# A change to a kernel

A Trainium2 kernel in raw Bass. Each change is traced through the code before it is run; then its result is given, and at the end why.

## The inputs

From the reference program:

~~~python
kernel_name = 'mk_flamingo_gated_d1_seqx_r4_ba3ac8'
~~~

The reference program's inputs, by name, type and shape:

~~~text
x: float32 [32, 128, 512]
ctx_2048: float32 [32, 128, 512]
g_xattn: float32 [1]
g_ffn: float32 [1]
L0_xattn_Wq: float32 [128, 128]
L0_xattn_bq: float32 [128]
L0_xattn_Wk: float32 [128, 128]
L0_xattn_bk: float32 [128]
L0_xattn_Wv: float32 [128, 128]
L0_xattn_bv: float32 [128]
L0_ffn_rms_weight: float32 [512]
L0_ffn_router_w: float32 [512, 8]
L0_ffn_w_gate: float32 [8, 512, 256]
L0_ffn_w_up: float32 [8, 512, 256]
L0_ffn_w_down: float32 [8, 256, 512]
L0_ffn_sw_gate: float32 [512, 256]
L0_ffn_sw_up: float32 [512, 256]
L0_ffn_sw_down: float32 [256, 512]
~~~

## The kernel

This version passes the check below. Parts that the changes do not touch are left out, as marked.

~~~python
import struct
from contextlib import ExitStack
import concourse.bass as bass
from concourse import mybir
F32 = mybir.dt.float32
BF16 = mybir.dt.bfloat16
F32R = mybir.dt.float32r
ALU = mybir.AluOpType
ACT = mybir.ActivationFunctionType
I32 = mybir.dt.int32
AX_X = mybir.AxisListType.X
P = 128
HEADS = 8
DH = P // HEADS
L = 512
KT = L // P
LN_EPS = 1e-5
RMS_EPS = 1e-6
DMA = 16
HI, MID, LO = range(3)
LOW = 1
K_PARTS = (HI, MID, LO, HI, MID, HI)
Q_PARTS = (HI, HI, HI, MID, MID, LO)
def runs(parts):
    out = []
    for at, part in enumerate(parts):
        if out and part == out[-1][1] + out[-1][2]:
            out[-1][2] += 1
        else:
            out.append([at, part, 1])
    return out
READS = len(runs(K_PARTS)) + len(runs(Q_PARTS))
STACK = len(K_PARTS) * DH
SHIFTED = STACK + 2
STEPS = HEADS * KT
PROJECT_AT = {22: (3, 0), 26: (3, 1), 7: (2, 2)}
EVAC_AT = {23: (3, 0), 27: (3, 1), 8: (2, 2)}
HIGH_AT = (25, 29)
MAX_AT = (18, 2)
ROW_AT = (22, 6)
VALUES_LATE = 2
TURN_TOKENS_AT = 10
LOGITS_AT = 14
MOMENTS2_AT = 7
MOMENTS_AT = 27
RECIP_AT = 13
GROUP = 4
EXPERTS = 8
FF = 256
CHUNKS = L // P
IN_RING, OUT_RING = 5, 2
ARENA = 34112
W_ROWS = CHUNKS + FF // P
TWO_ONES = struct.unpack("f", struct.pack("I", 0x3F803F80))[0]
FIRST_BITS = 0x5F3759DF
X_AHEAD = 7
SLOTS = 4
IN_PLACE = SLOTS - 1
EARLY = 3
STAGE_AT = 15
LOADED = 2 * W_ROWS * DMA
CHUNK = 4
SPARES = 3
SPARE = SPARES * P
QUIET_AT = 20
SHARED_PARTS_AT = range(1, 19, 3)
FIRST_TOKENS_AT = 20
FIRST_JOB_AT = 26
EXP_SLOT = 26
COUNT_SLOT = 29
TAKEN = -3.0e38
class Arena:
    def __init__(self, tensor, start=0):
        self.tensor, self.at = tensor, start
    def take(self, words, dtype=F32):
        view = self.tensor[:, self.at:self.at + words]
        self.at += words
        return view if dtype == F32 else view.bitcast(dtype)
def build(nc, x_d, ctx_d, g_xattn_d, g_ffn_d, wq_d, bq_d, wk_d, bk_d, wv_d, bv_d, rms_d, router_d, w_d, out_d):
    B = x_d.shape[0]
    T = B * P
    NT = 2 * B + EXPERTS - 1
    es = ExitStack()
    with es:
        def sem(name):
            return es.enter_context(nc.semaphore(name))
        def sb(name, shape, dt=F32):
            return es.enter_context(nc.sbuf_tensor(name, shape, dt))
        def psum(name, shape, dt=F32):
            return es.enter_context(nc.psum_tensor(name, shape, dt))
        def dram(name, shape, dt):
            return nc.dram_tensor(name, shape, dt, kind="Internal").ap()
        xs = sb("xs", [P, B, L])
        with ExitStack() as tiles:
            tiles.enter_context(nc.sbuf_tensor("below_raw", [P, 2 * (SLOTS - 1), W_ROWS, L], F32))
            raw_expert = tiles.enter_context(nc.sbuf_tensor("raw_expert", [P, W_ROWS, L], F32))
            shared_hi = tiles.enter_context(nc.sbuf_tensor("shared_hi", [P, W_ROWS, L], F32R))
            tiles.enter_context(nc.sbuf_tensor("below_shared_lo", [P, ARENA - 2 * SLOTS * W_ROWS * L - W_ROWS * L], F32))
            shared_lo = tiles.enter_context(nc.sbuf_tensor("shared_lo", [P, W_ROWS, L], F32R))
        with ExitStack() as tiles:
            tiles.enter_context(nc.sbuf_tensor("below_early", [P, 2 * IN_PLACE - 2, W_ROWS, L], F32))
            early = [[tiles.enter_context(nc.sbuf_tensor(f"early_{part}{i}", [P, CHUNKS, P], F32R))
                      for part in ("hi", "lo")] for i in range(EARLY)]
            early_act_parts = [[tiles.enter_context(nc.sbuf_tensor(f"early_act_{part}{i}", [P, FF // P, P], F32R))
                                for part in ("hi", "lo")] for i in range(2)]
            early_act = [tiles.enter_context(nc.sbuf_tensor(f"early_act{i}", [P, FF], F32))[:] for i in range(2)]
        with ExitStack() as tiles:
            def under(name, shape, dt=F32R):
                return tiles.enter_context(nc.sbuf_tensor(name, shape, dt))
# ... lines 110 to 118 left out
        q_stack = [a.take(HEADS * L // 2, BF16).rearrange("p (h l) -> p h l", h=HEADS) for _ in range(3)]
        probs = [a.take(GROUP * L).rearrange("p (j l) -> p j l", j=GROUP) for _ in range(3)]
        k_stack = [a.take(HEADS * L // 2, BF16).rearrange("p (h l) -> p h l", h=HEADS) for _ in range(3)]
        v_ones = [a.take(KT * HEADS * 2 * DH).rearrange("p (t h e) -> p t h e", t=KT, h=HEADS) for _ in range(3)]
# ... lines 123 to 126 left out
        parts = [[a.take(L // 2, BF16) for _ in range(3)] for _ in range(2)]
# ... lines 128 to 151 left out
        C = CHUNK * EXPERTS
        N_CHUNKS = B // CHUNK
        REGION = B * P
        MAP_TILES = EXPERTS * B + EXPERTS - 1
        def by_token(v):
            return v.rearrange("p (t e) -> p t e", e=EXPERTS)
        def by_expert(v):
            return v.rearrange("p (e t) -> p e t", e=EXPERTS)
# ... lines 160 to 169 left out
        row_max = [sb(f"row_max{i}", [P, HEADS * KT]) for i in range(2)]
# ... lines 171 to 178 left out
        before = sb("before", [P, P], BF16)
# ... lines 180 to 186 left out
        base, region, le_e = (a.take(EXPERTS) for _ in range(3))
# ... lines 188 to 201 left out
        need_of = dead_stats.take(NT, I32)
        slot_of = dead_stats.take(NT, I32)
        slot_end = dead_stats.take(EXPERTS, I32)
        added_of = route[:, 0:NT].bitcast(I32)
        banks = [psum(f"bank{i}", [P, L]) for i in range(8)]
        E_BANKS, M_BANKS = 3, 3
        e_ps = banks[0:E_BANKS]
        m_ps = banks[E_BANKS:E_BANKS + M_BANKS]
        pv_ps, misc_ps = banks[6:8]
        parts_d = [[dram(f"parts_{n}{i}", (HEADS, 3, DH, L), BF16) for i in range(2)] for n in "kq"]
        pv_d = dram("pv_d", (HEADS, 2 * DH, L), F32)
        rden_d = dram("rden_d", (HEADS, L), F32)
        h_d = dram("h_d", (T + SPARE, L), F32)
        ht_d = dram("ht_d", (B, P, L), F32)
        map_d = dram("map_d", (MAP_TILES * P, 2), F32)
        split_d = dram("split_d", (EXPERTS - IN_PLACE, 2, P, W_ROWS, L), F32)
        s_first = sem("s_first")
        s_const = sem("s_const")
        s_setup = sem("s_setup")
        s_ones = sem("s_ones")
        s_x = [sem(f"s_xin{i}") for i in range(4)]
        s_ctx = [sem(f"s_ctx{i}") for i in range(2)]
        s_dve = sem("s_dve")
        s_rstd = sem("s_rstd")
        s_tanh = sem("s_tanh")
        s_gate = sem("s_gate")
        s_pool = sem("s_pool")
        s_xn = sem("s_xn")
        s_proj = sem("s_proj")
        s_evac = sem("s_evac")
        s_hi = sem("s_hi")
        s_part = sem("s_part")
        s_wr = [sem(f"s_wr{i}") for i in range(2)]
        s_rd = [sem(f"s_rd{i}") for i in range(3)]
        s_ms = sem("s_ms")
        s_mx = sem("s_mx")
# ... lines 238 to 273 left out
        s_iota = sem("s_iota")
# ... lines 275 to 297 left out
        G_PS = banks[4:6]
        Y_PS = banks[2:4]
        T_PS = banks[0:2]
        A_PS = banks[6]
        R_PS = banks[7]
        JOBS = B + NT
        def tokens_of(j):
            return early[j % EARLY] if j < B else h_parts[j % 2]
        def act_of(j):
            return early_act[j % 2] if j < B else routed_act[j % 2]
        def act_parts_of(j):
            return early_act_parts[j % 2] if j < B else act_parts[j % 2]
        def flat(v):
            return v[:].rearrange("p c n -> p (c n)")
        STAGED = [(e, r) for e in range(IN_PLACE, EXPERTS) for r in range(W_ROWS)]
        PLACED_JOBS = {0: range(7, 13), 13: range(20, 26), 26: range(B + 1, B + 7)}
        LOAD_AT = {j + r: (e, r) for e, j in enumerate(PLACED_JOBS) for r in range(W_ROWS)}
        SHARED_ROWS = {B - 5: (5,), B - 4: (4, 3), B - 3: (2, 1), B - 2: (0,)}
        PLACED_AT = {j: (e, r) for e, jobs in enumerate(PLACED_JOBS.values()) for r, j in enumerate(jobs)}
        CHOICES_AT = 10
        EXP_AT = 12
        COUNT_AT = 13
        PLACES_AT = 14
        TABLE_AT = 16
        MOMENTS_JOB = 6
        TURN_AT = 24
        n_const = 4
        TURNS = range(-3, B)
        ROUTER_JOBS = {0: B - 3, 4: B - 2, 9: B - 1}
        def is_b(b):
            return 0 <= b < B
        block = es.enter_context(nc.Block())
        def ones_rows(stack):
            return stack[STACK:SHIFTED, :, :].rearrange("p h l -> p (h l)").bitcast(F32)
        @block.sync
        def _(sp):
            def load(dst, src):
                sp.dma_start(dst, src).then_inc(s_const, DMA)
            def spare(rows):
                return rows.unsqueeze(1).broadcast_to([P, SPARES, L])
            def load_x(b):
                if b >= 4:
                    sp.wait_ge(s_rstd, b - 3)
                sp.dma_start(xs[:, b, :], x_d[b]).then_inc(s_x[b % 4], DMA)
            def load_ctx(b):
                if b >= 2:
                    sp.wait_ge(s_proj, 3 * (b - 2) + 3)
                sp.dma_start(ctx_in[b % 2], ctx_d[b]).then_inc(s_ctx[b % 2], DMA)
            def load_first(dst, src):
                sp.dma_start(dst, src).then_inc(s_first, DMA)
            load_ctx(0)
            load_first(wk[:], wk_d)
# ... lines 350 to 357 left out
            for b in range(1, X_AHEAD - 3):
                load_x(b)
            def write(b, n, part):
                if b >= 2 and part == HI:
                    sp.wait_ge(s_rd[(b - 2) % 3], READS * DMA * ((b - 2) // 3 + 1))
                if part == HI:
                    sp.wait_ge(s_hi, 2 * b + n + 1)
                else:
                    sp.wait_ge(s_part, 4 * b + 2 * n + part)
                sp.dma_start(parts_d[n][b % 2][:, part, :, :], parts[n][part]).then_inc(s_wr[n], DMA)
            def read(b, n):
                sp.wait_ge(s_wr[n], 3 * DMA * (b + 1))
                if b >= 3 and n == 0:
                    sp.wait_ge(s_es, STEPS * (b - 2))
                src = parts_d[n][b % 2]
                stack = (k_stack, q_stack)[n][b % 3]
                order = (K_PARTS, Q_PARTS)[n]
                for at, part, k in runs(order):
                    sp.dma_start(stack[at * DH:(at + k) * DH, :, :],
                                 src[:, part:part + k].rearrange("h t d l -> (t d) h l")
                                 ).then_inc(s_rd[b % 3], DMA)
            def store_values(b):
                sp.wait_ge(s_u, 2 * b + 2)
                sp.wait_ge(s_fin, 2 * DMA * b)
                sp.dma_start(pv_d.rearrange("(g h) e l -> (h e) g l", g=2), pv_sb).then_inc(s_w, DMA)
            def load_denominators(b):
                sp.wait_ge(s_w, DMA * (b + 1))
                if b:
                    sp.wait_ge(s_rc, b)
                sp.dma_start(den_c, pv_d[:, DH, :].rearrange("h (c w) -> h c w", c=DH)).then_inc(s_sc, DMA)
            def store_reciprocals(b):
                sp.wait_ge(s_rc, b + 1)
                sp.dma_start(rden_d, rden_c).then_inc(s_r, DMA)
            def load_values(b):
                sp.wait_ge(s_r, DMA * (b + 1))
                if b:
                    sp.wait_ge(s_x2, b)
                sp.dma_start(pv_rden, rden_d.unsqueeze(1).broadcast_to([HEADS, DH, L])).then_inc(s_fin, DMA)
                sp.dma_start(pv_num, pv_d[:, 0:DH, :]).then_inc(s_fin, DMA)
            def store_tokens(b):
                sp.wait_ge(s_h, b + 1)
                sp.dma_start(h_d[b * P:(b + 1) * P, :], tok).then_inc(s_hst, DMA)
                if b == 0:
                    sp.dma_start(h_d[T:T + SPARE, :].rearrange("(k p) l -> p k l", p=P), spare(tok)).then_inc(s_hst, DMA)
            def store_turned(b):
                sp.wait_ge(s_hf, b + 1)
                sp.dma_start(ht_d[b], tok_t).then_inc(s_hts, DMA)
            def load_staged(k):
                e, r = STAGED[k]
                if k:
                    sp.wait_ge(s_sl, k)
                sp.dma_start(staged_raw, w_d[1 + e, :, r, :]).then_inc(s_raw, DMA)
            def store_staged(k):
                e, r = STAGED[k]
                for part, done in enumerate((s_sh, s_sl)):
                    sp.wait_ge(done, k + 1)
                    sp.dma_start(split_d[e - IN_PLACE, part, :, r, :], staged[part][:].bitcast(F32)).then_inc(s_sst, DMA)
            def source(j):
                sp.wait_ge(s_hts, DMA * (j + 1))
                if j >= 2:
                    sp.wait_ge(s_hr, j - 1)
                sp.dma_start(h_t[j % 2], ht_d[j].rearrange("p n -> p n")).then_inc(s_src[j % 2], DMA)
            for i in TURNS:
# ... lines 421 to 453 left out
                for r in SHARED_ROWS.get(i, ()):
                    if r == 2:
                        sp.wait_ge(s_sst, 2 * DMA * len(STAGED))
                    sp.dma_start(w_shared[:, r, :], w_d[0, :, r, :]).then_inc(s_wsh, DMA)
                if i == B - 2:
# ... lines 459 to 468 left out
            def load_expert(e, r):
                if e and r == 0:
                    sp.wait_ge(s_wrt, W_ROWS * e)
                sp.dma_start(raw_expert[:, r, :], w_d[1 + e, :, r, :]).then_inc(s_praw, DMA)
            def replace_expert(e):
                if e == IN_PLACE:
                    sp.wait_ge(s_wrt, W_ROWS * IN_PLACE)
                    sp.wait_ge(s_eid, 1)
                    sp.wait_ge(s_sst, 2 * DMA * len(STAGED))
                else:
                    sp.wait_ge(s_wrt, W_ROWS * IN_PLACE + LOADED * (e - IN_PLACE))
# ... lines 480 to 517 left out
            for r in range(OUT_RING):
                sp.wait_ge(s_acc[r], DMA * len(range(r, NT, OUT_RING)))
        @block.gpsimd
        def _(pool):
            links = [0]
            def link(ins):
                links[0] += 1
                ins.then_inc(s_pool, 1)
                pool.wait_ge(s_pool, links[0])
# ... lines 527 to 529 left out
            def refine(r, b):
                for _ in range(3):
                    link(nc.gpsimd.tensor_scalar(newton[:], r, r, arg[:, b:b + 1], ALU.mult, ALU.mult))
                    link(nc.gpsimd.tensor_scalar(newton[:], newton[:], -0.5, 1.5, ALU.mult, ALU.add))
                    link(nc.gpsimd.tensor_tensor(r, r, newton[:], ALU.mult))
            def normalise(b):
                pool.wait_ge(s_rstd, b + 1)
                refine(rstd[:, b:b + 1], b)
                link(nc.gpsimd.tensor_scalar(nmr[:, b:b + 1], mv[:, b, 0:1], rstd[:, b:b + 1], -1.0,
                                             ALU.mult, ALU.mult))
                if b >= 2:
                    pool.wait_ge(s_proj, 3 * (b - 2) + 2)
                nc.gpsimd.tensor_scalar(xn[b % 2], xs[:, b, :], rstd[:, b:b + 1], nmr[:, b:b + 1],
                                        ALU.mult, ALU.add).then_inc(s_xn, 1)
            def split(b, n):
                pool.wait_ge(s_hi, 2 * b + n + 1)
                pool.wait_ge(s_part, 4 * b + 2 * n)
                pool.wait_ge(s_wr[n], 3 * DMA * b)
                hi, mid, lo = parts[n]
                nc.gpsimd.tensor_tensor(mid, proj[n], hi, ALU.subtract).then_inc(s_part, 1)
                link(nc.gpsimd.tensor_tensor(rest, proj[n], hi, ALU.subtract))
                pool.wait_ge(s_part, 4 * b + 2 * n + 1)
                nc.gpsimd.tensor_tensor(lo, rest, mid, ALU.subtract).then_inc(s_part, 1)
                pool.wait_ge(s_part, 4 * b + 2 * n + 2)
            def add_attention(b):
                pool.wait_ge(s_fin, 2 * DMA * (b + 1))
                if b == 0:
                    pool.wait_ge(s_gate, 1)
                link(nc.gpsimd.tensor_tensor(pv_num, pv_num, pv_rden, ALU.mult))
                link(nc.gpsimd.tensor_scalar(pv_num, pv_num, tgates[:, 0:1], tg_bv[:], ALU.mult, ALU.add))
                nc.gpsimd.tensor_tensor(xs[:, b, :], xs[:, b, :], pv_num, ALU.add).then_inc(s_x2, 1)
                pool.wait_ge(s_x2, b + 1)
            link(nc.gpsimd.memset(before[:], 0.0))
            nc.gpsimd.affine_select(out=before[:], in_=before[:], compare_op=ALU.is_gt, fill=-1.0, base=0,
                                    pattern=[[1, P]], channel_multiplier=-1).then_inc(s_setup, 1)
            nc.gpsimd.memset(ones[:], 1.0).then_inc(s_setup, 1)
            for out, pattern, base_value, cm in (
                    (slot_i, [[1, P]], T, 0),
# ... lines 568 to 572 left out
                    (slots[:, 0, :], [[P, B]], 0, 1)):
                nc.gpsimd.iota(out, pattern=pattern, base=base_value, channel_multiplier=cm).then_inc(s_iota, 1)
            def tokens(b):
                pool.wait_ge(s_guess, b + 1)
# ... lines 577 to 584 left out
                link(nc.gpsimd.tensor_scalar(tok, xs[:, b, :], r, nmr2[:, b:b + 1], ALU.mult, ALU.add))
                nc.gpsimd.tensor_tensor(tok, tok, w_rms, ALU.mult).then_inc(s_h, 1)
                pool.wait_ge(s_h, b + 1)
            def staged_low(k):
                pool.wait_ge(s_sh, k + 1)
                if k:
                    pool.wait_ge(s_sst, 2 * DMA * k)
                nc.gpsimd.tensor_tensor(staged[LOW][:], staged_raw, staged[HI][:].bitcast(F32), ALU.subtract
                                        ).then_inc(s_sl, 1)
            def scatter(b):
                if b == 0:
                    pool.wait_ge(s_map0, 3 * DMA)
                pool.wait_ge(s_slot, b // CHUNK + 1)
                for k in range(2):
                    nc.gpsimd.indirect_dma_start(
                        map_d, bass.IndirectOffsetOnAxis(ap=slots[:, k, b:b + 1], axis=0),
                        meta[:, k, b, :], None).then_inc(s_sc2, DMA)
            normalise(0)
            for v, k in zip(v_ones[1:], k_stack[1:]):
                link(nc.gpsimd.memset(v[:, :, :, DH:], 1.0))
                link(nc.gpsimd.memset(ones_rows(k), TWO_ONES))
            for i in TURNS:
                if is_b(i + 2) and i + 2 > 0:
                    split(i + 2, 1)
                if is_b(i + 4):
                    normalise(i + 4)
                if is_b(i - 2):
                    tokens(i - 2)
                if 0 <= i + 2 < len(STAGED):
                    staged_low(i + 2)
# ... lines 615 to 624 left out
            nc.gpsimd.iota(added_all.bitcast(I32), pattern=[[DMA, (NT + 1) // OUT_RING], [0, OUT_RING]], base=DMA,
                           channel_multiplier=0).then_inc(s_iota, 1)
            for b in range(B - 2 * CHUNK, B):
                scatter(b)
# ... lines 629 to 633 left out
            def gather(i):
                if i >= IN_RING:
                    pool.wait_ge(s_tr, B + i - IN_RING + 1)
                nc.gpsimd.indirect_dma_start(gathered[i % IN_RING], None, h_d,
                                             bass.IndirectOffsetOnAxis(ap=ids[:, i:i + 1], axis=0)
                                             ).then_inc(s_got[i % IN_RING], DMA)
            def add_to_output(i):
                if i > OUT_RING:
                    added = pool.value_load(added_of[0:1, i:i + 1], min_val=DMA, max_val=DMA * NT)
                pool.wait_ge(s_yrt, i + 1)
                if 1 <= i <= OUT_RING:
                    pool.wait_ge(s_acc[i - 1], DMA)
                elif i:
                    pool.wait_ge(s_acc[(i - 1) % OUT_RING], added)
                nc.gpsimd.indirect_dma_start(out_d, bass.IndirectOffsetOnAxis(ap=ids[:, i:i + 1], axis=0),
                                             y_sb[i % OUT_RING], None, compute_op=ALU.add
                                             ).then_inc(s_acc[i % OUT_RING], DMA)
# ... lines 651 to 663 left out
        def _(dve):
            links = [0]
            def link(ins):
                links[0] += 1
                ins.then_inc(s_dve, 1)
                dve.wait_ge(s_dve, links[0])
            def chain(*ops):
                for n, op in enumerate(ops):
                    if n:
                        dve.wait_ge(s_dve, done)
                        yield
                    ins = op()
                    if n < len(ops) - 1:
                        links[0] += 1
                        done = links[0]
                        ins.then_inc(s_dve, 1)
            def run(steps):
                for _ in steps:
                    pass
            def advance(steps, n):
                for _ in range(n):
                    next(steps)
            def first_value(r, b):
                half = half_i[:, b:b + 1]
                return (lambda: nc.vector.tensor_single_scalar(half, arg[:, b:b + 1].bitcast(I32), 1,
                                                               ALU.arith_shift_right),
                        lambda: nc.vector.tensor_scalar(r.bitcast(I32), half, -1.0, float(FIRST_BITS),
                                                        ALU.mult, ALU.add))
            def moments(b):
                dve.wait_ge(s_x[b % 4], DMA * (b // 4 + 1))
                shift, first = first_value(rstd[:, b:b + 1], b)
                return chain(lambda: nc.vector.bn_stats(stats[:, b, :], xs[:, b, :]),
                             lambda: nc.vector.bn_aggr(mv[:, b, :], stats[:, b, :]),
                             lambda: nc.vector.tensor_scalar_add(arg[:, b:b + 1], mv[:, b, 1:2], LN_EPS),
                             shift, lambda: first().then_inc(s_rstd, 1))
            def moments2(b):
                dve.wait_ge(s_x2, b + 1)
                shift, first = first_value(r2[:, b:b + 1], b)
                return chain(lambda: nc.vector.bn_stats(stats[:, b, :], xs[:, b, :]),
                             lambda: nc.vector.bn_aggr(mv2[:, b, :], stats[:, b, :]),
                             lambda: nc.vector.tensor_scalar(arg[:, b:b + 1], mv2[:, b, 1:2], 1.0 + RMS_EPS,
                                                             LN_EPS * RMS_EPS, ALU.mult, ALU.add),
                             shift, lambda: first().then_inc(s_guess, 1))
            def split_first(n):
                dve.wait_ge(s_hi, n + 1)
                if n:
                    dve.wait_ge(s_part, 2)
                hi, mid, lo = parts[n]
                nc.vector.tensor_tensor(mid, proj[n], hi, ALU.subtract).then_inc(s_part, 1)
                link(nc.vector.tensor_tensor(rest, proj[n], hi, ALU.subtract))
                dve.wait_ge(s_part, 2 * n + 1)
                nc.vector.tensor_tensor(lo, rest, mid, ALU.subtract).then_inc(s_part, 1)
            def take_logits(b):
                dve.wait_ge(s_lg, b + 1)
                if b == 0:
                    dve.wait_ge(s_map0, 3 * DMA)
                nc.vector.tensor_copy(logits[:, b * EXPERTS:(b + 1) * EXPERTS], misc_ps[:, 0:EXPERTS]
                                      ).then_inc(s_lc, 1)
            def invert(b):
                dve.wait_ge(s_sc, DMA * (b + 1))
                if b:
                    dve.wait_ge(s_r, DMA * b)
                nc.vector.reciprocal(rden_c, den_c).then_inc(s_rc, 1)
            def maximum(b, u):
                dve.wait_ge(s_ms, STEPS * b + u + 1)
                if u == 0 and b >= 2:
                    dve.wait_ge(s_mt, 2 * (b - 2) + 2)
                nc.vector.reduce_max(row_max[b % 2][:, u:u + 1], m_ps[(STEPS * b + u) % M_BANKS][:], AX_X).then_inc(s_mx, 1)
            def maxima_rows(b, half):
                n = GROUP * KT
                dve.wait_ge(s_mt, 2 * b + half + 1)
                if b:
                    dve.wait_ge(s_row[half], 2 * DMA * b)
                return chain(
                    lambda: nc.vector.tensor_scalar(m_rows[half][:, 0, :], misc_ps[0:n, 0:P], -1.0, None, ALU.mult),
                    lambda: nc.vector.scalar_tensor_tensor(m_rows[half][:, 1, :], misc_ps[0:n, 0:P], -1.0,
                                                           m_rows[half][:, 0, :], ALU.mult, ALU.subtract
                                                           ).then_inc(s_mr, 1))
            run(moments(0))
            split_first(0)
            nc.vector.memset(v_ones[0][:, :, :, DH:], 1.0).then_inc(s_ones, 1)
            split_first(1)
            run(moments(1))
            nc.vector.memset(ones_rows(k_stack[0]), TWO_ONES).then_inc(s_ones, 1)
            dve.wait_ge(s_tanh, 1)
            dve.wait_ge(s_first, 4 * DMA)
            nc.vector.tensor_tensor(tg_bv[:], tgates[:, 0:1], bias[:, 2:3], ALU.mult).then_inc(s_gate, 1)
            dve.wait_ge(s_iota, 7)
            for v in (rank, region, tile_p, tile_no[:]):
                link(nc.vector.tensor_copy(v, v.bitcast(I32)))
            link(nc.vector.tensor_copy(base, region))
            for k in range(2):
                link(nc.vector.tensor_copy(meta[:, k, :, 0], slots[:, 0, :]))
# ... lines 757 to 764 left out
            TT = nc.vector.tensor_tensor
            def each(v):
                return v.unsqueeze(2).broadcast_to([P, CHUNK, EXPERTS])
            def choose(k, p):
                return (lambda: nc.vector.reduce_max(top[:, k, :], by_token(p), AX_X),
                        lambda: TT(by_token(r_tmp), by_token(p), each(top[:, k, :]), ALU.is_equal),
                        lambda: TT(r_tmp, r_tmp, rank, ALU.mult),
                        lambda: nc.vector.reduce_max(top[:, 2, :], by_token(r_tmp), AX_X),
                        lambda: TT(by_token(pick[k]), by_token(rank), each(top[:, 2, :]), ALU.is_equal))
            def choices(c):
                own = logits[:, C * c:C * (c + 1)]
                dve.wait_ge(s_lc, CHUNK * (c + 1))
                return chain(
                    *choose(0, own),
                    lambda: nc.vector.scalar_tensor_tensor(left, pick[0], TAKEN, own, ALU.mult, ALU.add),
                    *choose(1, left),
                    lambda: TT(top[:, 3, :], top[:, 1, :], top[:, 0, :], ALU.subtract),
                    lambda: TT(by_expert(chosen[:]).rearrange("p e t -> p t e"), by_token(pick[0]), by_token(pick[1]),
                               ALU.add).then_inc(s_ch, 1))
            def take_counts(c):
                dve.wait_ge(s_cnt, c + 1)
                nc.vector.tensor_copy(counts, misc_ps[:, 0:2 * C]).then_inc(s_cc, 1)
            def places(c):
# ... lines 788 to 793 left out
                return chain(
# ... lines 795 to 805 left out
                    lambda: nc.vector.reduce_sum(top[:, 6, :], by_token(r_tmp), AX_X),
                    lambda: nc.vector.tensor_copy(slots[:, 1, at], top[:, 6, :]).then_inc(s_slot, 1))
            def shared_parts(r):
                dve.wait_ge(s_wsh, W_ROWS * DMA)
                if r == 0:
                    dve.wait_ge(s_part, 4 * B)
                return chain(
                    lambda: nc.vector.tensor_copy(shared_hi[:, r, :], w_shared[:, r, :]),
                    lambda: nc.vector.tensor_tensor(shared_lo[:, r, :], w_shared[:, r, :],
                                                    shared_hi[:, r, :].bitcast(F32), ALU.subtract).then_inc(s_wsp, 1))
            def first_tokens():
                hi, lo = (flat(v) for v in tokens_of(0))
                dve.wait_ge(s_src[0], DMA)
                dve.wait_ge(s_es, STEPS * (B - 1))
                return chain(lambda: nc.vector.tensor_copy(hi, h_t[0]),
                             lambda: nc.vector.tensor_tensor(lo, h_t[0], hi.bitcast(F32), ALU.subtract
                                                             ).then_inc(s_hr, 1))
# ... lines 823 to 854 left out
            def tile_table():
                dve.wait_ge(s_slot, N_CHUNKS)
                dve.wait_ge(s_iota, 8)
                link(nc.vector.tensor_copy(added_all, added_all.bitcast(I32)))
                shift = P.bit_length() - 1
# ... lines 860 to 887 left out
            def placed_low(e, r):
                dve.wait_ge(s_ph, W_ROWS * e + r + 1)
                nc.vector.tensor_tensor(w_ring[:, e, LOW, r, :], raw_expert[:, r, :], w_ring[:, e, HI, r, :].bitcast(F32),
                                        ALU.subtract).then_inc(s_wrt, 1)
            def tokens_low(j):
                hi, lo = (flat(v) for v in tokens_of(j))
                dve.wait_ge(s_hh, j)
                whole = h_t[j % 2] if j < B else T_PS[j % 2][:]
                nc.vector.tensor_tensor(lo, whole, hi.bitcast(F32), ALU.subtract).then_inc(s_hr, 1)
            def act_low(j):
                hi, lo = (flat(v) for v in act_parts_of(j))
                dve.wait_ge(s_at, j + 1)
                nc.vector.tensor_tensor(lo, A_PS[:, 0:FF], hi.bitcast(F32), ALU.subtract).then_inc(s_al, 1)
            def times_up(j):
                dve.wait_ge(s_si, j + 1)
                if j >= 2:
                    dve.wait_ge(s_ta, j - 1)
                nc.vector.tensor_tensor(act_of(j), hidden[j % 2], G_PS[j % 2][:, FF:2 * FF], ALU.mult).then_inc(s_a, 1)
            def add_shared(j):
                dve.wait_ge(s_dn, j + 1)
                nc.vector.scalar_tensor_tensor(xs[:, j, :], Y_PS[j % 2][:], tgates[:, 1:2], xs[:, j, :],
                                               ALU.mult, ALU.add).then_inc(s_ysh, 1)
# ... lines 910 to 951 left out
        def _(act_e):
# ... lines 953 to 966 left out
            def high_part(b, n):
                act_e.wait_ge(s_evac, 3 * b + n + 1)
                nc.scalar.copy(parts[n][HI], proj[n]).then_inc(s_hi, 1)
            def exponential(b, s):
                n = STEPS * b + s
                act_e.wait_ge(s_es, n + 1)
                group, j = divmod(n, GROUP)
                if j == 0 and group >= 3:
                    act_e.wait_ge(s_pv, group - 2)
                nc.scalar.activation(probs[group % 3][:, j, :], e_ps[n % E_BANKS][:], ACT.Exp,
                                     scale=float(DH) ** -0.5).then_inc(s_exp, 1)
            def take_values(b, g):
                act_e.wait_ge(s_pv, 8 * b + 4 * g + 4)
                if b:
                    act_e.wait_ge(s_w, DMA * b)
                nc.scalar.copy(pv_sb[:, g, :], pv_ps[:]).then_inc(s_u, 1)
            def take_turned(b):
                act_e.wait_ge(s_tr, b + 1)
                if b:
                    act_e.wait_ge(s_lg, b)
                    act_e.wait_ge(s_hts, DMA * b)
                nc.scalar.copy(tok_t.rearrange("p c n -> p (c n)"), misc_ps[:]).then_inc(s_hf, 1)
            def row(b, half):
                act_e.wait_ge(s_mr, 2 * b + half + 1)
                for n in range(2):
                    act_e.dma_start(q_stack[b % 3][STACK + n:STACK + n + 1, half * GROUP:(half + 1) * GROUP, :],
                                    m_rows[half][:, n, :]).then_inc(s_row[half], DMA)
            def staged_high(k):
                act_e.wait_ge(s_raw, DMA * (k + 1))
                if k:
                    act_e.wait_ge(s_sl, k)
                    act_e.wait_ge(s_sst, 2 * DMA * k)
                nc.scalar.copy(staged[HI][:], staged_raw).then_inc(s_sh, 1)
            def exponentials(c):
                act_e.wait_ge(s_ch, c + 1)
                nc.scalar.activation(top[:, 4, :], top[:, 3, :], ACT.Exp).then_inc(s_ex, 1)
# ... lines 1003 to 1028 left out
            def placed_high(e, r):
                if r == 0:
                    act_e.wait_ge(s_praw, DMA * W_ROWS * (e + 1))
                if e == IN_PLACE - 1:
                    act_e.wait_ge(s_dn, B)
                nc.scalar.copy(w_ring[:, e, HI, r, :], raw_expert[:, r, :]).then_inc(s_ph, 1)
            def silu(j):
                act_e.wait_ge(s_gu, j + 1)
                if j >= 2:
                    act_e.wait_ge(s_a, j - 1)
                nc.scalar.activation(hidden[j % 2], G_PS[j % 2][:, 0:FF], ACT.Silu).then_inc(s_si, 1)
            def weigh(i):
                j = B + i
                act_e.wait_ge(s_dn, j + 1)
                if i == 0:
                    act_e.wait_ge(s_ids, 1)
                if i == 0:
                    act_e.wait_ge(s_res[0], (min(B, IN_RING + OUT_RING) + 1) * DMA)
                if i >= OUT_RING:
                    act_e.wait_ge(s_acc[i % OUT_RING], DMA * (i // OUT_RING))
                nc.scalar.activation(y_sb[i % OUT_RING], Y_PS[j % 2][:], ACT.Copy, scale=wts[:, i:i + 1]).then_inc(s_yrt, 1)
            def take_act(j):
                act_e.wait_ge(s_ta, j + 1)
                if j >= 2:
                    act_e.wait_ge(s_dn, j - 1)
                nc.scalar.copy(flat(act_parts_of(j)[HI]), A_PS[:, 0:FF]).then_inc(s_at, 1)
            def take_tokens(j):
                if j < B:
                    act_e.wait_ge(s_src[j % 2], DMA * (j // 2 + 1))
                    whole = h_t[j % 2]
                    if j >= EARLY:
                        act_e.wait_ge(s_gu, j - EARLY + 1)
                else:
                    act_e.wait_ge(s_tr, j + 1)
                    whole = T_PS[j % 2][:]
                    if j >= B + 2:
                        act_e.wait_ge(s_gu, j - 1)
                nc.scalar.copy(flat(tokens_of(j)[HI]), whole).then_inc(s_hh, 1)
            for j in range(JOBS + 1):
                if j in ROUTER_JOBS:
# ... lines 1069 to 1082 left out
        def _(pe):
            misc_reader = [None]
            def take_misc(reader, count):
                if misc_reader[0]:
                    pe.wait_ge(*misc_reader[0])
                misc_reader[0] = (reader, count)
            def project(b, n):
# ... lines 1090 to 1098 left out
                if n < 2:
                    nc.tensor.matmul(misc_ps[:], (wk, wq)[n][:], ctx_in[b % 2] if n == 0 else xn[b % 2],
                                     start=True, stop=True).then_inc(s_proj, 1)
                    return
                for t in range(KT):
                    last = nc.tensor.matmul(misc_ps[:, t * P:(t + 1) * P], ctx_in[b % 2][:, t * P:(t + 1) * P], wv[:],
                                            start=True, stop=True)
                last.then_inc(s_proj, 1)
            def max_scores(b, u):
                h, qt = divmod(u, KT)
                n = STEPS * b + u
                if u == 0:
                    pe.wait_ge(s_rd[b % 3], READS * DMA * (b // 3 + 1))
                if n >= M_BANKS:
                    pe.wait_ge(s_mx, n - M_BANKS + 1)
                nc.tensor.matmul(m_ps[n % M_BANKS][:], q_stack[b % 3][0:STACK, h, qt * P:(qt + 1) * P],
                                 k_stack[b % 3][0:STACK, h, :], start=True, stop=True).then_inc(s_ms, 1)
            def turn_maxima(b, half):
                n = GROUP * KT
                if b == 0 and half == 0:
                    pe.wait_ge(s_setup, 1)
                pe.wait_ge(s_mx, STEPS * b + n * (half + 1))
                take_misc(s_mr, 2 * b + half + 1)
                nc.tensor.transpose(misc_ps[0:n, 0:P], row_max[b % 2][:, n * half:n * (half + 1)],
                                    ident[:]).then_inc(s_mt, 1)
            def exp_scores(b, s):
                g, kt, j = s // (GROUP * KT), s // GROUP % KT, s % GROUP
                h = GROUP * g + j
                n = STEPS * b + s
                if kt == 0 and j == 0:
                    pe.wait_ge(s_row[g], 2 * DMA * (b + 1))
                if n == 0:
                    pe.wait_ge(s_ones, 2)
                if n >= E_BANKS:
                    pe.wait_ge(s_exp, n - E_BANKS + 1)
                nc.tensor.matmul(e_ps[n % E_BANKS][:], k_stack[b % 3][0:SHIFTED, h, kt * P:(kt + 1) * P],
                                 q_stack[b % 3][0:SHIFTED, h, :], start=True, stop=True).then_inc(s_es, 1)
            def transpose_tile(out, src):
                for c in range(CHUNKS):
                    last = nc.tensor.transpose(out[:, c * P:(c + 1) * P], src[:, c * P:(c + 1) * P], ident[:])
                last.then_inc(s_tr, 1)
            def turn_tokens(b):
                take_misc(s_hf, b + 1)
                pe.wait_ge(s_h, b + 1)
                transpose_tile(misc_ps, tok)
            def router_logits(b):
                take_misc(s_lc, b + 1)
                for c in range(CHUNKS):
                    last = nc.tensor.matmul(misc_ps[:, 0:EXPERTS], tok_t[:, c, :], w_router[:, c, :],
                                            start=(c == 0), stop=(c == CHUNKS - 1))
                last.then_inc(s_lg, 1)
            def values(b, r):
                g, kt = divmod(r, KT)
                pair = 8 * b + r
                pe.wait_ge(s_exp, STEPS * b + GROUP * (r + 1))
                if r == 0:
                    pe.wait_ge(s_evac, 3 * b + 3)
                if kt == 0 and pair:
                    pe.wait_ge(s_u, pair // KT)
                for j in range(GROUP):
                    last = nc.tensor.matmul(pv_ps[2 * DH * j:2 * DH * (j + 1), :], v_ones[b % 3][:, kt, GROUP * g + j, :],
                                            probs[pair % 3][:, j, :], start=(kt == 0), stop=(kt == KT - 1))
                last.then_inc(s_pv, 1)
            def count_choices(c):
                take_misc(s_cc, c + 1)
                pe.wait_ge(s_ch, c + 1)
                if c == 0:
                    pe.wait_ge(s_setup, 3)
                nc.tensor.matmul(misc_ps[:, 0:C], before[:], chosen[:], start=True, stop=True)
                nc.tensor.matmul(misc_ps[:, C:2 * C], ones[:], chosen[:], start=True, stop=True).then_inc(s_cnt, 1)
            def turn_map():
                pe.wait_ge(s_map, DMA)
                for n in range(2):
                    last = nc.tensor.transpose(R_PS[:, n * P:n * P + NT], slot_map[0:NT, :, n], ident[0:NT, 0:NT])
                last.then_inc(s_mtr, 1)
            def tokens(i):
                pe.wait_ge(s_got[i % IN_RING], DMA * (i // IN_RING + 1))
                pe.wait_ge(s_hr, B + i - 1)
                transpose_tile(T_PS[i % 2], gathered[i % IN_RING])
            expert = {}
            def load_expert_of(j):
                if j == B:
                    pe.wait_ge(s_eid, 1)
                at = slice(j - B, j - B + 1)
                expert[j] = (pe.value_load(slot_of[0:1, at], min_val=0, max_val=SLOTS - 1),
                             pe.value_load(need_of[0:1, at], min_val=W_ROWS,
                                           max_val=W_ROWS * IN_PLACE + LOADED * (EXPERTS - IN_PLACE)))
            def routed_weights(j, part, row):
                return w_ring[:, bass.ds(expert[j][0], 1), part, row, :].rearrange("p e n -> p (e n)")
            def weights(j, part, row):
                return (shared_hi, shared_lo)[part][:, row, :] if j < B else routed_weights(j, part, row)
            def three_products(out, parts, j, first_row, chunks):
                hi, lo = parts
                for c in range(chunks):
                    for n, (v, part) in enumerate(((hi, 0), (hi, 1), (lo, 0))):
                        last = nc.tensor.matmul(out, v[:, c, :], weights(j, part, first_row + c),
                                                start=(c == 0 and n == 0), stop=(c == chunks - 1 and n == 2))
                return last
            def gate_up(j):
                pe.wait_ge(s_hr, j + 1)
                if j == 0:
                    pe.wait_ge(s_wsp, W_ROWS)
                    pe.wait_ge(s_mx, STEPS * B)
                if j >= B:
                    pe.wait_ge(s_wrt, expert[j][1])
                if j >= 2:
                    pe.wait_ge(s_a, j - 1)
                three_products(G_PS[j % 2][:], tokens_of(j), j, 0, CHUNKS).then_inc(s_gu, 1)
            def turn_act(j):
                pe.wait_ge(s_a, j + 1)
                if j:
                    pe.wait_ge(s_al, j)
                else:
                    pe.wait_ge(s_u, 2 * B)
                for f in range(FF // P):
                    last = nc.tensor.transpose(A_PS[:, f * P:(f + 1) * P], act_of(j)[:, f * P:(f + 1) * P], ident[:])
                last.then_inc(s_ta, 1)
            def down(j):
                pe.wait_ge(s_al, j + 1)
                if j == 0:
                    pe.wait_ge(s_exp, STEPS * B)
                if j >= 2:
                    if j - 2 < B:
                        pe.wait_ge(s_ysh, j - 1)
                    else:
                        pe.wait_ge(s_yrt, j - 1 - B)
                three_products(Y_PS[j % 2][:], act_parts_of(j), j, CHUNKS, FF // P).then_inc(s_dn, 1)
            for i in TURNS:
                for s in range(STEPS):
                    if is_b(i):
                        exp_scores(i, s)
                    if is_b(i + 1):
                        max_scores(i + 1, s)
                    if s % GROUP == VALUES_LATE:
                        if s < GROUP and is_b(i - 1):
                            values(i - 1, STEPS // GROUP - 1)
                        if s >= GROUP and is_b(i):
                            values(i, s // GROUP - 1)
                    if s == MAX_AT[1] and is_b(i):
                        turn_maxima(i, 1)
                    if s == MAX_AT[0] and is_b(i + 1):
# ... lines 1240 to 1270 left out
def kernel(**inputs):
# ... lines 1272 to 1274 left out
    def attention(name):
        return inputs["L0_xattn_" + name]
    def ffn(name):
        return inputs["L0_ffn_" + name]
# ... lines 1279 to 1292 left out
    tensors = [nc.dram_tensor(name, value.shape, mybir.dt.from_np(value.dtype), kind="ExternalInput").ap()
               for name, value in arrays.items()]
    tensors.append(nc.dram_tensor("out", (tokens + SPARE, L), F32, kind="ExternalOutput").ap())
# ... lines 1296 to 1299 left out
~~~

## The check

Each version is built for the chip and then run in the instruction-level simulator with its race detector on. The run must end, and the outputs must be finite and agree with the reference within bounds. A version can fail by a data race, a semaphore race, a deadlock, NaN or inf, wrong values, a read of memory that it has not written, or a refusal by the build. The simulator fills memory that was never written with NaN and refuses most reads of bytes that still belong to an earlier tile. The race detector takes semaphore waits and drains, with what follows from them, as order. Queue order serves between TensorE's matmuls and transposes, except in the row-tile case below; on another engine it does not order a compute instruction's write after an earlier compute instruction's read, whatever the distance. It also counts as data races, when nothing orders them, two engines on one PSUM bank and 32-partition quadrant, reads included; two matmuls from different row tiles of one tiling mode into one bank and quadrant; and two Pool instructions in which different Q7 cores both read or both write the same 16 partitions, the cores being counted from each operand's start partition. A wait on an engine's compute instruction covers its earlier compute instructions. Most reads of SBUF or PSUM bytes last written under another tensor's name are refused, padding included.

## Change 1, to the kernel above

~~~diff
--- before.py
+++ after.py
@@ -19,8 +19,9 @@
 DMA = 16
 HI, MID, LO = range(3)
 LOW = 1
-K_PARTS = (HI, MID, LO, HI, MID, HI)
-Q_PARTS = (HI, HI, HI, MID, MID, LO)
+STORED = ((LO, MID, HI), (HI, MID, LO))
+FIRST = ((MID, HI, HI), (HI, HI, MID))
+SECOND = ((LO, MID, HI), (HI, MID, LO))
 def runs(parts):
     out = []
     for at, part in enumerate(parts):
@@ -29,18 +30,21 @@
         else:
             out.append([at, part, 1])
     return out
-READS = len(runs(K_PARTS)) + len(runs(Q_PARTS))
-STACK = len(K_PARTS) * DH
-SHIFTED = STACK + 2
+def stored_runs(parts, n):
+    return runs([STORED[n].index(part) for part in parts[n]])
+READS = 2 * sum(len(stored_runs(parts, n)) for parts in (FIRST, SECOND) for n in range(2))
+STACK = 3 * DH
+LANE = P // 2
+SHIFTED = LANE + STACK
 STEPS = HEADS * KT
-PROJECT_AT = {22: (3, 0), 26: (3, 1), 7: (2, 2)}
-EVAC_AT = {23: (3, 0), 27: (3, 1), 8: (2, 2)}
-HIGH_AT = (25, 29)
+PROJECT_AT = {24: (3, 0), 28: (3, 1), 8: (2, 2)}
+EVAC_AT = {25: (3, 0), 29: (3, 1), 9: (2, 2)}
+HIGH_AT = (27, 31)
 MAX_AT = (18, 2)
 ROW_AT = (22, 6)
 VALUES_LATE = 2
-TURN_TOKENS_AT = 10
-LOGITS_AT = 14
+TURN_TOKENS_AT = 12
+LOGITS_AT = 16
 MOMENTS2_AT = 7
 MOMENTS_AT = 27
 RECIP_AT = 13
@@ -67,7 +71,7 @@
 FIRST_TOKENS_AT = 20
 FIRST_JOB_AT = 26
 EXP_SLOT = 26
-COUNT_SLOT = 29
+COUNT_SLOT = 30
 TAKEN = -3.0e38
 class Arena:
     def __init__(self, tensor, start=0):
@@ -208,7 +212,7 @@
         e_ps = banks[0:E_BANKS]
         m_ps = banks[E_BANKS:E_BANKS + M_BANKS]
         pv_ps, misc_ps = banks[6:8]
-        parts_d = [[dram(f"parts_{n}{i}", (HEADS, 3, DH, L), BF16) for i in range(2)] for n in "kq"]
+        parts_d = [[dram(f"parts_{n}{i}", (3, DH, HEADS, L), BF16) for i in range(2)] for n in "kq"]
         pv_d = dram("pv_d", (HEADS, 2 * DH, L), F32)
         rden_d = dram("rden_d", (HEADS, L), F32)
         h_d = dram("h_d", (T + SPARE, L), F32)
@@ -219,6 +223,7 @@
         s_const = sem("s_const")
         s_setup = sem("s_setup")
         s_ones = sem("s_ones")
+        s_blank = [sem(f"s_blank{i}") for i in range(3)]
         s_x = [sem(f"s_xin{i}") for i in range(4)]
         s_ctx = [sem(f"s_ctx{i}") for i in range(2)]
         s_dve = sem("s_dve")
@@ -327,8 +332,10 @@
         def is_b(b):
             return 0 <= b < B
         block = es.enter_context(nc.Block())
-        def ones_rows(stack):
-            return stack[STACK:SHIFTED, :, :].rearrange("p h l -> p (h l)").bitcast(F32)
+        def middle_rows(stack):
+            return stack[LANE // 2:LANE, :, :].rearrange("p h l -> p (h l)").bitcast(F32)
+        def lane(v, a):
+            return v.rearrange("p (g a j) l -> p a g (j l)", g=2, a=2)[:, a, :, :]
         @block.sync
         def _(sp):
             def load(dst, src):
@@ -364,18 +371,22 @@
                     sp.wait_ge(s_hi, 2 * b + n + 1)
                 else:
                     sp.wait_ge(s_part, 4 * b + 2 * n + part)
-                sp.dma_start(parts_d[n][b % 2][:, part, :, :], parts[n][part]).then_inc(s_wr[n], DMA)
+                sp.dma_start(parts_d[n][b % 2][STORED[n].index(part)].rearrange("d h l -> h d l"), parts[n][part]
+                             ).then_inc(s_wr[n], DMA)
             def read(b, n):
                 sp.wait_ge(s_wr[n], 3 * DMA * (b + 1))
                 if b >= 3 and n == 0:
                     sp.wait_ge(s_es, STEPS * (b - 2))
+                if b < 3 and n == 0:
+                    sp.wait_ge(s_blank[b], 2)
                 src = parts_d[n][b % 2]
                 stack = (k_stack, q_stack)[n][b % 3]
-                order = (K_PARTS, Q_PARTS)[n]
-                for at, part, k in runs(order):
-                    sp.dma_start(stack[at * DH:(at + k) * DH, :, :],
-                                 src[:, part:part + k].rearrange("h t d l -> (t d) h l")
-                                 ).then_inc(s_rd[b % 3], DMA)
+                for a in range(2):
+                    for row, parts_at in ((LANE * a, FIRST), (LANE * (1 - a), SECOND)):
+                        for at, part, k in stored_runs(parts_at, n):
+                            sp.dma_start(lane(stack[row + at * DH:row + (at + k) * DH, :, :], a),
+                                         lane(src[part:part + k].rearrange("t d h l -> (t d) h l"), a)
+                                         ).then_inc(s_rd[b % 3], DMA)
             def store_values(b):
                 sp.wait_ge(s_u, 2 * b + 2)
                 sp.wait_ge(s_fin, 2 * DMA * b)
@@ -599,10 +610,12 @@
                     nc.gpsimd.indirect_dma_start(
                         map_d, bass.IndirectOffsetOnAxis(ap=slots[:, k, b:b + 1], axis=0),
                         meta[:, k, b, :], None).then_inc(s_sc2, DMA)
+            for n in (1, 2):
+                nc.gpsimd.memset(middle_rows(q_stack[n]), 0.0).then_inc(s_blank[n], 1)
             normalise(0)
-            for v, k in zip(v_ones[1:], k_stack[1:]):
-                link(nc.gpsimd.memset(v[:, :, :, DH:], 1.0))
-                link(nc.gpsimd.memset(ones_rows(k), TWO_ONES))
+            for n in (1, 2):
+                link(nc.gpsimd.memset(v_ones[n][:, :, :, DH:], 1.0))
+                nc.gpsimd.memset(middle_rows(k_stack[n]), TWO_ONES).then_inc(s_blank[n], 1)
             for i in TURNS:
                 if is_b(i + 2) and i + 2 > 0:
                     split(i + 2, 1)
@@ -725,10 +738,13 @@
                     dve.wait_ge(s_r, DMA * b)
                 nc.vector.reciprocal(rden_c, den_c).then_inc(s_rc, 1)
             def maximum(b, u):
-                dve.wait_ge(s_ms, STEPS * b + u + 1)
+                if u % 2 == 0:
+                    dve.wait_ge(s_ms, STEPS * b + u + 2)
                 if u == 0 and b >= 2:
                     dve.wait_ge(s_mt, 2 * (b - 2) + 2)
-                nc.vector.reduce_max(row_max[b % 2][:, u:u + 1], m_ps[(STEPS * b + u) % M_BANKS][:], AX_X).then_inc(s_mx, 1)
+                half, w = divmod(u, GROUP * KT)
+                at = GROUP * KT * half + GROUP * KT // 2 * (w % 2) + w // 2
+                nc.vector.reduce_max(row_max[b % 2][:, at:at + 1], m_ps[(STEPS * b + u) % M_BANKS][:], AX_X).then_inc(s_mx, 1)
             def maxima_rows(b, half):
                 n = GROUP * KT
                 dve.wait_ge(s_mt, 2 * b + half + 1)
@@ -739,12 +755,13 @@
                     lambda: nc.vector.scalar_tensor_tensor(m_rows[half][:, 1, :], misc_ps[0:n, 0:P], -1.0,
                                                            m_rows[half][:, 0, :], ALU.mult, ALU.subtract
                                                            ).then_inc(s_mr, 1))
+            nc.vector.memset(middle_rows(q_stack[0]), 0.0).then_inc(s_blank[0], 1)
+            nc.vector.memset(middle_rows(k_stack[0]), TWO_ONES).then_inc(s_blank[0], 1)
+            nc.vector.memset(v_ones[0][:, :, :, DH:], 1.0).then_inc(s_ones, 1)
             run(moments(0))
             split_first(0)
-            nc.vector.memset(v_ones[0][:, :, :, DH:], 1.0).then_inc(s_ones, 1)
             split_first(1)
             run(moments(1))
-            nc.vector.memset(ones_rows(k_stack[0]), TWO_ONES).then_inc(s_ones, 1)
             dve.wait_ge(s_tanh, 1)
             dve.wait_ge(s_first, 4 * DMA)
             nc.vector.tensor_tensor(tg_bv[:], tgates[:, 0:1], bias[:, 2:3], ALU.mult).then_inc(s_gate, 1)
@@ -1105,14 +1122,17 @@
                                             start=True, stop=True)
                 last.then_inc(s_proj, 1)
             def max_scores(b, u):
-                h, qt = divmod(u, KT)
+                g, w = divmod(u // 2, GROUP * KT // 2)
+                j, qt = divmod(w, KT)
                 n = STEPS * b + u
                 if u == 0:
                     pe.wait_ge(s_rd[b % 3], READS * DMA * (b // 3 + 1))
-                if n >= M_BANKS:
-                    pe.wait_ge(s_mx, n - M_BANKS + 1)
-                nc.tensor.matmul(m_ps[n % M_BANKS][:], q_stack[b % 3][0:STACK, h, qt * P:(qt + 1) * P],
-                                 k_stack[b % 3][0:STACK, h, :], start=True, stop=True).then_inc(s_ms, 1)
+                if n + 1 >= M_BANKS:
+                    pe.wait_ge(s_mx, n + 1 - M_BANKS + 1)
+                for a in range(2):
+                    rows, h = slice(LANE * a, LANE * a + STACK), GROUP * g + 2 * a + j
+                    nc.tensor.matmul(m_ps[(n + a) % M_BANKS][:], q_stack[b % 3][rows, h, qt * P:(qt + 1) * P],
+                                     k_stack[b % 3][rows, h, :], start=True, stop=True).then_inc(s_ms, 1)
             def turn_maxima(b, half):
                 n = GROUP * KT
                 if b == 0 and half == 0:
@@ -1128,7 +1148,7 @@
                 if kt == 0 and j == 0:
                     pe.wait_ge(s_row[g], 2 * DMA * (b + 1))
                 if n == 0:
-                    pe.wait_ge(s_ones, 2)
+                    pe.wait_ge(s_ones, 1)
                 if n >= E_BANKS:
                     pe.wait_ge(s_exp, n - E_BANKS + 1)
                 nc.tensor.matmul(e_ps[n % E_BANKS][:], k_stack[b % 3][0:SHIFTED, h, kt * P:(kt + 1) * P],
@@ -1227,7 +1247,7 @@
                 for s in range(STEPS):
                     if is_b(i):
                         exp_scores(i, s)
-                    if is_b(i + 1):
+                    if s % 2 == 0 and is_b(i + 1):
                         max_scores(i + 1, s)
                     if s % GROUP == VALUES_LATE:
                         if s < GROUP and is_b(i - 1):
~~~

### Trace

1. Hunks in the diff's order.
- Constants: `STORED`, `FIRST`, `SECOND` replace the part orders; `READS` is recomputed; `STACK` = 48, `LANE` = 64, `SHIFTED` = 112; the schedule slots for project, evacuate, high part, token turn and logits move.
- `COUNT_SLOT` goes from 29 to 30.
- `parts_d` becomes (3, DH, HEADS, L).
- New semaphores `s_blank[0..2]`.
- `middle_rows` (partitions 32:64) replaces `ones_rows`; `lane` picks half of the heads.
- `write` and `read`: new DRAM views, a wait on `s_blank`, stack rows from 0 and from 64, `s_rd`.
- Pool: new memsets of `q_stack[1..2]`; the `k_stack[1..2]` memsets lose `link` and increment `s_blank`.
- `maximum`: waits on `s_ms` on even `u` only; new column `at` of `row_max`.
- VectorE: three memsets move to the head of the queue; `s_ones` keeps one increment.
- `max_scores`: two matmuls per call into `m_ps`, new `s_mx` wait.
- `exp_scores` waits for `s_ones` 1.
- `max_scores` is called on even `s`.

2. Does `READS` match the DMAs issued? For k the stored indices are LO 0, MID 1, HI 2: `FIRST` gives 1,2,2 (two runs), `SECOND` gives 0,1,2 (one run). For q, `FIRST` gives 0,0,1 (two runs), `SECOND` 0,1,2 (one run). The sum is 6, so `READS` = 12. Each `read(b, n)` issues 2 × 3 = 6 DMAs, 12 per batch. `max_scores` waits for 192 at b = 0 and 384 at b = 3, the full counts.

3. Are the products the same? As (k, q) pairs, `FIRST` is (MID,HI), (HI,HI), (HI,MID) and `SECOND` is (LO,HI), (MID,MID), (HI,LO): the six pairs of the old lists. `lane` splits h = 4g + 2a + j. Heads with a = 0 hold `FIRST` in rows 0:48 and `SECOND` in rows 64:112; heads with a = 1 hold the reverse. `exp_scores` sums rows 0:112 and gets all six for either. `write` puts partition 16h + d at `[stored index][d, h]` through "d h l -> h d l", and `read` takes `(t d) h l`; both sides of a run are (16k, 2, 1024) bf16, with no cast.

4. Who writes rows 48:64 before `exp_scores` reads them? The memsets cover rows 32:64 of all six stacks: ones in k, zeros in q. The DMAs then overwrite rows 32:48, after `sp.wait_ge(s_blank[b], 2)`, which is the whole count of each semaphore. That wait stands under `n == 0`; the call order of `read` is in lines left out. `row` now writes q rows 48 and 49, behind `s_mr`, `s_mt`, `s_mx`, `s_ms`, `s_rd` and so behind `s_blank`. Rows 50:64 add 1 × 0. No unwritten row is read.

5. The PSUM ring. The call at n writes banks n % 3 from rows 0:48 and (n + 1) % 3 from rows 64:112 of `m_ps`: two row tiles, two banks, and start partitions 0 and 64 are allowed tile positions.
- n = 0: banks 0, 1, no `s_mx` wait.
- n = 2: banks 2, 0, wait `s_mx` ≥ 1; reduction 0 has read bank 0, after `s_ms` ≥ 2.
- n = 4: banks 1, 2, wait ≥ 3, covering reductions 1 and 2.
- n = 30: banks 0, 1, wait ≥ 29, covering reductions 27 and 28.
Each bank changes row tile only across that semaphore chain. Reduction 1 reads bank 1 while the call at n = 2 writes banks 2 and 0, so VectorE and TensorE do not share a bank. An odd `u` follows the wait `s_ms` ≥ n + 2 of its even neighbour on the same queue.

6. The column `at`. For u = 1: half 0, at = 8, which is head 2, qt 0; TensorE wrote a = 1, h = 2, qt = 0 there. For u = 8: at = 4, head 1, qt 0; TensorE has w = 4, j = 1. For u = 31: at = 16 + 8 + 7 = 31, head 7, qt 3. The order h·4 + qt is kept. The maximum now comes from three products only; the same shift enters numerator and denominator and differs from the true maximum by low-order terms, so it cancels.

7. `s_ones`: one increment, one printed wait for 1. The ones in `k_stack[0]` reach TensorE through `s_blank[0]` and `s_rd[0]`. The linked `v_ones[n]` memset completes before the memset that brings `s_blank[n]` to 2. The VectorE memsets start at partition 32, span one quadrant and write fp32.

8. Neighbours of the new Pool instructions. `nc.gpsimd.memset(middle_rows(q_stack[n]), 0.0).then_inc(s_blank[n], 1)` starts at partition 32. Counted from that start, core 0 writes partitions 32 to 47 and core 1 writes 48 to 63. Earlier in the queue, `affine_select(out=before[:], ...)` writes a [P, P] tile from partition 0, where cores 2 and 3 write those same partitions. Is the pair ordered? The last Pool wait before them is the `link` on `memset(before[:], 0.0)`, which comes ahead of `affine_select`. That instruction increments `s_setup`, `memset(ones[:], 1.0)` does the same, the iotas increment `s_iota`, and Pool waits on none of these before the new memsets. The Trainium skill, GPSIMD Engine Reference, states that consecutive Pool instructions form no barrier between the cores: a core starts the next instruction once its own share is done. The check counts different cores writing the same 16 partitions as a data race. This pair meets that condition.

9. The same question on the other side. After the q memsets comes `normalise(0)`, whose only entry wait is `pool.wait_ge(s_rstd, 1)`; VectorE reaches that increment without waiting on `s_blank[1]` or `s_blank[2]`, so the first write to `newton[:]` is not ordered after them. In the next loop, the `k_stack[1]` memset (cores 0 and 1 on partitions 32:64) is followed directly by `memset(v_ones[2][:, :, :, DH:], 1.0)` from partition 0, whose `link` waits only after it. The old loop had a wait before and after each offset memset, through the two `link` calls; the wait after the k memset went away with its `link`. This is a second unordered pair on printed lines.

10. The moved schedule slots act through the TensorE, VectorE and ScalarE loops, `evacuate` and `project`, parts of which are left out; a deadlock or a `misc_ps` misorder from them cannot be traced. All slots stay below `STEPS` = 32. SBUF and PSUM use does not grow.

11. Weighing. Counts, layout, PSUM ring and values close in steps 2 to 7. The Pool pairs of steps 8 and 9 lack an ordering wait on every schedule and sit in the setup, before any changed slot of step 10 takes effect. The forecast is a data race between Q7 cores at the first `middle_rows(q_stack[1])` memset.

Verdict before the run: it fails with a data race (chance of passing: 7 in 100).

### Result

The version failed with a data race.

~~~text
RaceCondition: Serialization hazard (Pool instruction with Q7 core 2 writing SBUF partitions 32-47 then Pool instruction with Q7 core 0 writing SBUF partitions 32-47): the earlier instruction is Pool instruction #17 and engine Pool is only synchronized with Pool instructions through #8 when the current instruction issues; two Q7 cores both reading, or both writing, the same 16 SBUF partitions at the same time can corrupt data and hang the Pool engine (seen on trn2 hardware). Make the Pool engine wait for the earlier instruction's completion before it issues the current one.
Earlier instruction:
I-2141 :  PL Iota out=[dt.int32@slots_set:[[64, 128], [1, 32]]] pattern=[[128, 32]] base=0 channel_multiplier=1  update:S[s_iota]++1
Current instruction:
I-2142 :  PL Memset out=[dt.float32@arena_set+1093632:[[34112, 32], [1, 2048]]] mode=Const constant=0  update:S[s_blank1]++1
~~~

## Trying a fix

Steps 8 and 9 found it. The message's #17 is the last iota, on `slots[:, 0, :]`, rather than `affine_select`; the current instruction is the `q_stack[1]` memset with `s_blank1`, and #8 fits the linked `before` memset. The waits step 9 misses are needed too.

~~~diff
--- before.py
+++ after.py
@@ -611,10 +611,13 @@
                         map_d, bass.IndirectOffsetOnAxis(ap=slots[:, k, b:b + 1], axis=0),
                         meta[:, k, b, :], None).then_inc(s_sc2, DMA)
+            pool.wait_ge(s_iota, 7)
             for n in (1, 2):
                 nc.gpsimd.memset(middle_rows(q_stack[n]), 0.0).then_inc(s_blank[n], 1)
+                pool.wait_ge(s_blank[n], 1)
             normalise(0)
             for n in (1, 2):
                 link(nc.gpsimd.memset(v_ones[n][:, :, :, DH:], 1.0))
                 nc.gpsimd.memset(middle_rows(k_stack[n]), TWO_ONES).then_inc(s_blank[n], 1)
+                pool.wait_ge(s_blank[n], 2)
             for i in TURNS:
                 if is_b(i + 2) and i + 2 > 0:
~~~

Waiting for `s_iota` 7, the count VectorE already uses, covers #17 and everything before it. The `s_blank` waits order each offset memset before the next full-height Pool write, and their later increments follow on Pool itself. None of the new waits depends on another engine, so they add no deadlock. The main risk is a fault hidden until now in the left-out schedule of step 10. Chance of passing: 77 in 100.

The patched version passed the check.

The run confirms that the reported pair is gone and shows no further fault in this check; the patched version was not run on a chip. It cures the fault. `pool.wait_ge(s_blank[1], 1)` is more order than needed: both q memsets start at partition 32, so each core keeps its partitions, and the wait for `s_blank[2]` covers both. That overlap is given up. The added waits were tested only together.

## Why change 1 failed

The check's rule decides: two Pool instructions in which different Q7 cores both read or both write the same 16 partitions need a completion wait or an explicit drain between them, cores being counted from each operand's start. Before the change the `link` calls around each offset memset of `ones_rows(k)` supplied it; the new `q_stack[1]` memset follows the iotas without one. On trn2 such a meeting has been seen to corrupt data and hang the engine; whether it happens depends on timing.

The trace in hindsight. Step 8 decided it. Two side remarks are inexact and decide nothing: step 1 says that three VectorE memsets move, but that of `q_stack[0]` is new; step 7 says that the VectorE memsets start at partition 32, which does not hold for that of `v_ones[0]`. Step 8 took `affine_select` as the earlier partner; that pair was unordered too, and the step also lists the iotas as not waited for.

The message names only the place of step 8; the patched version also mends the second place, of step 9. Whether those pairs alone fail was not run.

Steps 4 (order of `read`), 9 (shape of `newton`) and 10 rested on left-out lines. The simulator pass with only Pool waits added settles step 10's doubt about the moved slots for this check.

To carry over. When a change adds, moves or unlinks a Pool compute instruction, look for every other one in which different Q7 cores, counted from each operand's start partition, both read or both write the same 16 partitions. Such a pair needs a completion wait, direct or through another engine, or an explicit drain between the two, even when the tensors differ or other instructions stand between them.
